# Layer-0 causal masking for the row maxima, moved from mask matmuls on the tensor engine into the vector engine's reduction

A Trainium2 kernel in raw Bass, reviewed for correctness before it was run.

## The reference

~~~python
import numpy as np
import jax
import jax.numpy as jnp
def _softmax(x, axis=-1):
    return jax.nn.softmax(x, axis=axis)
def _gelu(x):
    return jax.nn.gelu(x, approximate=True)
def _silu(x):
    return jax.nn.silu(x)
def _sigmoid(x):
    return jax.nn.sigmoid(x)
def _layernorm(x, axis=-1, eps=1e-05):
    m = jnp.mean(x, axis=axis, keepdims=True)
    v = jnp.var(x, axis=axis, keepdims=True)
    return (x - m) / jnp.sqrt(v + eps)
def _scatter_add(tgt, idx, src, axis=0):
    return tgt.at[idx].add(src)
def _segment_sum(src, seg, n):
    return jax.ops.segment_sum(src, seg, n)
kernel_name = 'mk_seq_preln_d2_jaxref_r8_5a2305'
def setup_inputs(seed: int=0):
    np.random.seed(seed)
    _w = jnp.asarray
    def _L0_attn_setup():
        import jax, jax.numpy as jnp
        import numpy as np
        NUM_HEADS = 16
        LAMBDA = 0.1
        HADAMARD_SCALE = 0.05
        ROPE_BASE = 10000.0
        def _rope(t):
            hd = t.shape[-1]
            S = t.shape[2]
            half = hd // 2
            inv_freq = 1.0 / ROPE_BASE ** (jnp.arange(half, dtype=jnp.float32) / half)
            ang = jnp.arange(S, dtype=jnp.float32)[:, None] * inv_freq[None, :]
            cos = jnp.cos(ang).astype(t.dtype)
            sin = jnp.sin(ang).astype(t.dtype)
            t1, t2 = (t[..., :half], t[..., half:])
            return jnp.concatenate([t1 * cos - t2 * sin, t2 * cos + t1 * sin], axis=-1)
        def _rotate_half(t):
            half = t.shape[-1] // 2
            return jnp.concatenate([-t[..., half:], t[..., :half]], axis=-1)
        key = jax.random.key(seed)
        ks = jax.random.split(key, 6)
        B, S, D = (2, 256, 128)
        scale = 1.0 / np.sqrt(D).astype(np.float32)
        x = jax.random.normal(ks[0], (B, S, D), jnp.float32)
        Wq = jax.random.normal(ks[1], (D, D), jnp.float32) * scale
        Wk = jax.random.normal(ks[2], (D, D), jnp.float32) * scale
        Wv = jax.random.normal(ks[3], (D, D), jnp.float32) * scale
        Wo = jax.random.normal(ks[4], (D, D), jnp.float32) * scale
        gate_w = jax.random.normal(ks[5], (D // NUM_HEADS,), jnp.float32) * 0.01
        return {'x': x, 'Wq': Wq, 'Wk': Wk, 'Wv': Wv, 'Wo': Wo, 'gate_w': gate_w}
    _L0_attn_in = _L0_attn_setup()
    def _L0_ffn_setup():
        import jax, jax.numpy as jnp
        import numpy as np
        HIDDEN = 128
        INTER = 512
        key = jax.random.key(seed)
        k1, k2, k3, k4, k5 = jax.random.split(key, 5)
        hidden_states = jax.random.normal(k1, (4, 256, HIDDEN), dtype=jnp.float32)
        W1 = jax.random.normal(k2, (HIDDEN, INTER), dtype=jnp.float32) * (1.0 / np.sqrt(HIDDEN))
        b1 = jax.random.normal(k3, (INTER,), dtype=jnp.float32) * 0.02
        W2 = jax.random.normal(k4, (INTER, HIDDEN), dtype=jnp.float32) * (1.0 / np.sqrt(INTER))
        b2 = jax.random.normal(k5, (HIDDEN,), dtype=jnp.float32) * 0.02
        return {'hidden_states': hidden_states, 'W1': W1, 'b1': b1, 'W2': W2, 'b2': b2}
    _L0_ffn_in = _L0_ffn_setup()
    def _L1_attn_setup():
        import jax, jax.numpy as jnp
        import numpy as np
        import math
        H = 16
        EPS = 1e-05
        key = jax.random.key(seed)
        ks = jax.random.split(key, 4)
        B, T, D = (2, 256, 128)
        s = 1.0 / math.sqrt(D)
        return {'x': jax.random.normal(ks[0], (B, T, D), dtype=jnp.float32), 'ln_g': jnp.ones((D,), jnp.float32), 'ln_b': jnp.zeros((D,), jnp.float32), 'Wq': jax.random.normal(ks[1], (D, D), jnp.float32) * s, 'bq': jnp.zeros((D,), jnp.float32), 'Wk': jax.random.normal(ks[2], (D, D), jnp.float32) * s, 'bk': jnp.zeros((D,), jnp.float32), 'Wv': jax.random.normal(ks[3], (D, D), jnp.float32) * s, 'bv': jnp.zeros((D,), jnp.float32)}
    _L1_attn_in = _L1_attn_setup()
    def _L1_ffn_setup():
        import jax, jax.numpy as jnp
        import numpy as np
        DIM = 128
        HIDDEN = 384
        SCALE = 1.0 / 127.0
        def _dequant(w_int, dtype):
            return w_int.astype(dtype) * jnp.asarray(SCALE, dtype)
        key = jax.random.key(seed)
        k_x, k_g, k_u, k_d = jax.random.split(key, 4)
        x = jax.random.normal(k_x, (4, 256, DIM), dtype=jnp.float32)
        w_gate = jax.random.randint(k_g, (HIDDEN, DIM), -127, 128, dtype=jnp.int32)
        w_up = jax.random.randint(k_u, (HIDDEN, DIM), -127, 128, dtype=jnp.int32)
        w_down = jax.random.randint(k_d, (DIM, HIDDEN), -127, 128, dtype=jnp.int32)
        return {'x': x, 'w_gate': w_gate, 'w_up': w_up, 'w_down': w_down}
    _L1_ffn_in = _L1_ffn_setup()
    _d = {'L0_attn_x': _L0_attn_in['x'], 'L0_attn_Wq': _L0_attn_in['Wq'], 'L0_attn_Wk': _L0_attn_in['Wk'], 'L0_attn_Wv': _L0_attn_in['Wv'], 'L0_attn_Wo': _L0_attn_in['Wo'], 'L0_attn_gate_w': _L0_attn_in['gate_w'], 'L0_ffn_W1': _L0_ffn_in['W1'], 'L0_ffn_b1': _L0_ffn_in['b1'], 'L0_ffn_W2': _L0_ffn_in['W2'], 'L0_ffn_b2': _L0_ffn_in['b2'], 'L1_attn_ln_g': _L1_attn_in['ln_g'], 'L1_attn_ln_b': _L1_attn_in['ln_b'], 'L1_attn_Wq': _L1_attn_in['Wq'], 'L1_attn_bq': _L1_attn_in['bq'], 'L1_attn_Wk': _L1_attn_in['Wk'], 'L1_attn_bk': _L1_attn_in['bk'], 'L1_attn_Wv': _L1_attn_in['Wv'], 'L1_attn_bv': _L1_attn_in['bv'], 'L1_ffn_w_gate': _L1_ffn_in['w_gate'], 'L1_ffn_w_up': _L1_ffn_in['w_up'], 'L1_ffn_w_down': _L1_ffn_in['w_down']}
    _x0 = _d['L0_attn_x']
    _d['L0_attn_x'] = jax.random.normal(jax.random.fold_in(jax.random.key(seed), 1), (8, 256, 128), dtype=_x0.dtype)
    del _x0
    return _d
def reference(L0_attn_x, L0_attn_Wq, L0_attn_Wk, L0_attn_Wv, L0_attn_Wo, L0_attn_gate_w, L0_ffn_W1, L0_ffn_b1, L0_ffn_W2, L0_ffn_b2, L1_attn_ln_g, L1_attn_ln_b, L1_attn_Wq, L1_attn_bq, L1_attn_Wk, L1_attn_bk, L1_attn_Wv, L1_attn_bv, L1_ffn_w_gate, L1_ffn_w_up, L1_ffn_w_down):
    def _L0_attn_ref(x, Wq, Wk, Wv, Wo, gate_w):
        import jax, jax.numpy as jnp
        import numpy as np
        NUM_HEADS = 16
        LAMBDA = 0.1
        HADAMARD_SCALE = 0.05
        ROPE_BASE = 10000.0
        def _rope(t):
            hd = t.shape[-1]
            S = t.shape[2]
            half = hd // 2
            inv_freq = 1.0 / ROPE_BASE ** (jnp.arange(half, dtype=jnp.float32) / half)
            ang = jnp.arange(S, dtype=jnp.float32)[:, None] * inv_freq[None, :]
            cos = jnp.cos(ang).astype(t.dtype)
            sin = jnp.sin(ang).astype(t.dtype)
            t1, t2 = (t[..., :half], t[..., half:])
            return jnp.concatenate([t1 * cos - t2 * sin, t2 * cos + t1 * sin], axis=-1)
        def _rotate_half(t):
            half = t.shape[-1] // 2
            return jnp.concatenate([-t[..., half:], t[..., :half]], axis=-1)
        B, S, D = x.shape
        H = NUM_HEADS
        hd = D // H
        def heads(W):
            return (x @ W.T).reshape(B, S, H, hd).transpose(0, 2, 1, 3)
        Q = _rope(heads(Wq))
        K = _rope(heads(Wk))
        V = heads(Wv)
        causal = jnp.tril(jnp.ones((S, S), dtype=bool))
        inv_sqrt_d = 1.0 / jnp.sqrt(jnp.asarray(hd, x.dtype))
        def attend(q, k):
            s = (jnp.einsum('bhsd,bhtd->bhst', q, k) + LAMBDA * jnp.einsum('bhsd,bhtd->bhst', q * q, k * k)) * inv_sqrt_d
            s = jnp.where(causal, s, jnp.asarray(-1000000000.0, s.dtype))
            a = jax.nn.softmax(s, axis=-1)
            return jnp.einsum('bhst,bhtd->bhsd', a, V)
        out1 = attend(Q, K)
        out2 = attend(_rotate_half(Q), _rotate_half(K))
        out = 0.5 * (out1 + out2) + HADAMARD_SCALE * (out1 * out2) * gate_w
        out = out.transpose(0, 2, 1, 3).reshape(B, S, D)
        return out @ Wo.T
    def _L0_ffn_ref(hidden_states, W1, b1, W2, b2):
        import jax, jax.numpy as jnp
        import numpy as np
        HIDDEN = 128
        INTER = 512
        h = jax.nn.relu(jnp.einsum('bsh,hi->bsi', hidden_states, W1) + b1)
        return jnp.einsum('bsi,ih->bsh', h, W2) + b2
    def _L1_attn_ref(x, ln_g, ln_b, Wq, bq, Wk, bk, Wv, bv):
        import jax, jax.numpy as jnp
        import numpy as np
        import math
        H = 16
        EPS = 1e-05
        B, T, D = x.shape
        mu = jnp.mean(x, axis=-1, keepdims=True)
        var = jnp.mean(jnp.square(x - mu), axis=-1, keepdims=True)
        xn = (x - mu) * jax.lax.rsqrt(var + EPS) * ln_g + ln_b
        q = (xn @ Wq + bq).reshape(B, T, H, D // H)
        k = (xn @ Wk + bk).reshape(B, T, H, D // H)
        v = (xn @ Wv + bv).reshape(B, T, H, D // H)
        scale = 1.0 / math.sqrt(D // H)
        attn = jnp.einsum('bnhd,bmhd->bnmh', q, k) * scale
        w = jax.nn.softmax(attn, axis=2)
        y = jnp.einsum('bnmh,bmhd->bnhd', w, v).reshape(B, T, D)
        return y
    def _L1_ffn_ref(x, w_gate, w_up, w_down):
        import jax, jax.numpy as jnp
        import numpy as np
        DIM = 128
        HIDDEN = 384
        SCALE = 1.0 / 127.0
        def _dequant(w_int, dtype):
            return w_int.astype(dtype) * jnp.asarray(SCALE, dtype)
        wg = _dequant(w_gate, x.dtype)
        wu = _dequant(w_up, x.dtype)
        wd = _dequant(w_down, x.dtype)
        gate = jnp.einsum('bsd,hd->bsh', x, wg)
        up = jnp.einsum('bsd,hd->bsh', x, wu)
        h = jax.nn.silu(gate) * up
        return jnp.einsum('bsh,dh->bsd', h, wd)
    x = L0_attn_x
    x = x + _L0_attn_ref(_layernorm(x, axis=-1), L0_attn_Wq, L0_attn_Wk, L0_attn_Wv, L0_attn_Wo, L0_attn_gate_w)
    x = x + _L0_ffn_ref(_layernorm(x, axis=-1), L0_ffn_W1, L0_ffn_b1, L0_ffn_W2, L0_ffn_b2)
    x = x + _L1_attn_ref(_layernorm(x, axis=-1), L1_attn_ln_g, L1_attn_ln_b, L1_attn_Wq, L1_attn_bq, L1_attn_Wk, L1_attn_bk, L1_attn_Wv, L1_attn_bv)
    x = x + _L1_ffn_ref(_layernorm(x, axis=-1), L1_ffn_w_gate, L1_ffn_w_up, L1_ffn_w_down)
    return x
_drawn_inputs = setup_inputs
def setup_inputs(seed=0):
    import zlib
    import numpy as np
    out = dict(_drawn_inputs(seed))
    spreads = {'L1_attn_ln_g': (1.0, 0.2),
     'L1_attn_ln_b': (0.0, 0.1),
     'L1_attn_bq': (0.0, 0.56),
     'L1_attn_bk': (0.0, 2.0),
     'L1_attn_bv': (0.0, 0.1)}
    factors = {'L0_attn_gate_w': 200.0, 'L0_ffn_b1': 3.307}
    for name, (base, spread) in spreads.items():
        noise = np.random.default_rng([zlib.crc32(name.encode()), seed]).standard_normal(out[name].shape)
        drawn = base * np.exp(spread * noise) if base else spread * noise
        out[name] = jnp.asarray(drawn.astype(out[name].dtype))
    for name, factor in factors.items():
        out[name] = (out[name] * factor).astype(out[name].dtype)
    return out
~~~

## The kernel before

This version passed the check below.

Parts that the change does not touch are left out, as marked.

~~~python
from contextlib import ExitStack
import numpy as np
import concourse.bass as bass
from concourse import mybir
ALU = mybir.AluOpType
ACT = mybir.ActivationFunctionType
AX = mybir.AxisListType
F32 = mybir.dt.float32
F16 = mybir.dt.float16
BF16 = mybir.dt.bfloat16
I32 = mybir.dt.int32
U32 = mybir.dt.uint32
P = 128
B, S, D = 8, 256, 128
H, HD = 16, 8
TPB = S // P
INTER = 512
NI = INTER // P
HIDDEN = 384
NG = HIDDEN // P
HC = H // 2
LAM = 0.1
HADAMARD = 0.05
EPS = 1e-5
TWO_ONES = 0x3C003C00
SCALE = 1.0 / 127.0
QSCALE = 1.0 / float(np.sqrt(HD))
MROW = 96
RING = 8
ORDER = tuple((n // B, n % B) for n in range(2 * B))
NPH = len(ORDER)
PV = (6, 10, 14)
M0, M1 = 10, 1
EARLY = 4
TAIL = (("oT0", 1, 3, 6), ("zT", 1, 7, 7), ("wo", 1, 10, 6), ("xT1", 1, 15, 7), ("h0", 2, 3, 7), ("h1", 2, 5, 7),
        ("f", 2, 7, 6), ("xT2", 2, 12, 7), ("qk1", 2, 14, 6), ("v1", 3, 0, 6)), \
       (("oT1", 1, 3, 6), ("xT3", 1, 10, 6), ("gu0", 2, 3, 7), ("gu1", 2, 6, 6), ("gu2", 2, 12, 7), ("dn", 3, 0, 6))
STAGE_A = {4: dict(bn=-16, norm=-16, xT=-15, q=-13, k=-13, v=-10, rot_q=-12, rot_k=-11, sq_q=-11, sq_k=-10, hi=-9, lo=-7),
# ... lines 39 to 41 left out
A_BANK = {4: (6, 6, 7, 6), 5: (6, 6, 7, 6), 6: (6, 6, 7, 6), 7: (6, 7, 6, 7)}
LOADS = {(L, b): (L * B + b - 2, "mid") for L in range(2) for b in range(2, B)}
LOADS.update({(1, 0): (4, "late"), (1, 1): (5, "late")})
def phase(i):
    return ORDER[i] if 0 <= i < NPH else (None, None)
def when(L, b):
    return ORDER.index((L, b))
def bank_uses():
    uses = []
    for b in range(EARLY):
        p = b % 2
        uses += [(-100 + 4 * b + n, k, (name, b)) for n, (name, k) in
                 enumerate((("xT0", p), ("q", 2 + 3 * p), ("k", 3 + 3 * p), ("v0", 4 + 3 * p)))]
    for b, a in STAGE_A.items():
        uses += [(a[step], k, (name, b)) for name, step, k in zip(("xT0", "q", "k", "v0"), ("xT", "q", "k", "v"), A_BANK[b])]
    for i in range(NPH):
        uses += [(H * (i - 1) + M0, 7, ("mr0", i)), (H * i + M1, 7, ("mr1", i))]
        L, b = ORDER[i]
        uses += [(H * (i + off) + s, k, (name, b)) for name, off, s, k in TAIL[L]]
    place, count = {}, [0] * 8
    for _, k, name in sorted(uses):
        count[k] += 1
        place[name] = (k, count[k])
    return place, count
def head_of_slot(s):
    return 2 * (4 * (s // 8) + s % 4) + (s % 8) // 4
def program(nc, x, w0, tab, small, w1, wint, ident, masks, out):
    with ExitStack() as ctx:
        def sb(name, shape, dt=F32):
            return ctx.enter_context(nc.sbuf_tensor(name, shape, dt))
        def sem(name):
            return ctx.enter_context(nc.semaphore(name))
        scr = [nc.dram_tensor("scr0", [B, 2, 4, P, S], F16, kind="Internal").ap(),
               nc.dram_tensor("scr1", [B, 2, 2, P, S], F16, kind="Internal").ap()]
        NS = [4, 2]
        xs = sb("xs", [P, B * TPB, D])
        W0 = sb("W0", [P, 6 * D + INTER + NI * D])
        TAB = sb("TAB", [P, 2, 2 * S])
        SM = sb("SM", [P, 4 * D + NI + 5])
        W1 = sb("W1", [P, 3 * D])
        WI = sb("WI", [P, 3 * HIDDEN], I32)
        IDF = sb("IDF", [P, P])
        MSF = sb("MSF", [P, 3, P])
        MSK = sb("MSK", [P, 3, P], BF16)
        WGU = sb("WGU", [P, 2 * HIDDEN], F16)
        WD = sb("WD", [P, NG, D])
        wq, wrq, wk, wrk, wv, wo = [W0[:, n * D:(n + 1) * D] for n in range(6)]
        wi1 = W0[:, 6 * D:6 * D + INTER]
        wi2 = W0[:, 6 * D + INTER:].rearrange("p (n d) -> p n d", n=NI)
        gate_row, b2_row, bv_row = [SM[:, n * D:(n + 1) * D] for n in range(3)]
        b1_col = SM[:, 4 * D:4 * D + NI]
        g_col, b_col, bq_col, bk_col, bqs_col = [SM[:, 4 * D + NI + n:4 * D + NI + n + 1] for n in range(5)]
        EPSC = sb("EPSC", [P, 3, TPB])
        NMN = sb("NMN", [P, 4, 2, TPB])
        ZO = sb("ZO", [P, 2])
        STAT = sb("STAT", [P, 4, 2, TPB, 6])
        MV = sb("MV", [P, 4, 2, TPB, 2])
        VE = sb("VE", [P, 4, 2, TPB])
        RS = sb("RS", [P, 4, 2, TPB])
        HOLD = sb("HOLD", [P, 1])
        HELD = sb("HELD", [P, H])
        HELN = sb("HELN", [P, 4, 2])
        XN = [[sb(f"XN{n}{p}", [P, TPB, D]) for p in range(2)] for n in range(4)]
        XT = [[sb(f"XT{n}{p}", [P, S]) for p in range(2)] for n in range(3)]
        XHL = [sb(f"XHL{p}", [P, 2, S], F16) for p in range(2)]
        TQ = [sb(f"TQ{p}", [P, 2, 2 * S]) for p in range(2)]
        QR = [sb(f"QR{p}", [P, 2, 2, S]) for p in range(2)]
        PR = [sb(f"PR{p}", [P, 2, 4, S], F16) for p in range(2)]
        QR1 = [sb(f"QR1{p}", [P, 2, S]) for p in range(2)]
        PR1 = [sb(f"PR1{p}", [P, 2, 2, S], F16) for p in range(2)]
        VA = sb("VA", [P, B * TPB, D])
        VP = [sb(f"VP{p}", [P, TPB, H * 32]) for p in range(2)]
        QS = [[sb(f"QS{L}{p}", [P, H, S], F16) for p in range(2)] for L in range(2)]
        KS = [[sb(f"KS{L}{p}", [P, H, S], F16) for p in range(2)] for L in range(2)]
        PB = sb("PB", [P, RING, 2 * S])
        NM = [sb(f"NM{p}", [P, H, 3]) for p in range(2)]
        NMB = [sb(f"NMB{p}", [P, H]) for p in range(2)]
        MT = [[sb(f"MT{p}{c}", [HC, S], F16) for c in range(2)] for p in range(2)]
        OT = [[sb(f"OT{p}{c}", [P, S]) for c in range(2)] for p in range(2)]
        REC = sb("REC", [P, 16, 2])
        Y = sb("Y", [P, TPB * D])
        ZG = sb("ZG", [P, TPB * D])
        Z = sb("Z", [P, TPB * D])
        ZT = sb("ZT", [P, S])
        HR = sb("HR", [P, NI, S])
        TH = [sb(f"TH{j}", [P, S]) for j in range(NG)]
        GA = [sb(f"GA{j}", [P, S]) for j in range(2)]
        HG = sb("HG", [P, NG, S])
        bank = [ctx.enter_context(nc.psum_tensor(f"bank{n}", [P, 512], F32)) for n in range(8)]
        SB_, TB_, VB_ = bank[0:3], bank[3:5], bank[5]
        place, used = bank_uses()
        s_x = [sem(f"x_loaded_{n}") for n in range(4)]
        s_id, s_wqk, s_wv, s_tab = sem("identity_loaded"), sem("w0_qk_loaded"), sem("w0_v_loaded"), sem("rope_tables_loaded")
        s_msf, s_sm, s_w0 = sem("masks_loaded"), sem("small_loaded"), sem("rest_of_w0_loaded")
        s_w1, s_wi = sem("w1_loaded"), sem("wint_loaded")
        s_out = sem("out_stored")
        s_fill = [sem(f"bank{k}_filled") for k in range(8)]
        s_free = [sem(f"bank{k}_emptied") for k in range(8)]
        s_init = [[sem(f"stacks_cleared_{L}{p}") for p in range(2)] for L in range(2)]
        s_ones = [sem("stack_ones_0"), sem("stack_ones_1")]
        s_vz = sem("v_spread_cleared")
        s_v1 = sem("v_spread_ones")
        s_msk = sem("masks_narrowed")
        s_prep = sem("small_prepared")
        s_wprep = sem("weights_prepared")
        s_eps = sem("constants_set")
        s_zo = sem("zero_and_one")
        s_var = [sem(f"variance_{n}") for n in range(4)]
        s_stat = [sem(f"half_stats_{n}") for n in range(4)]
        s_rstd = [sem(f"rstd_{n}") for n in range(4)]
        s_xd = sem("normed_0_first")
        s_xn = [sem(f"normed_{n}") for n in range(4)]
        s_rot = sem("rope_sums")
        s_sq = sem("rope_squares")
        s_hi, s_lo = sem("hi_0"), sem("lo_0")
        s_scr = [[sem(f"scratch_{L}{p}") for p in range(2)] for L in range(2)]
        s_hi1, s_lo1 = sem("hi_1"), sem("lo_1")
        s_st = [[[sem(f"stack_{L}{p}{c}") for c in range(2)] for p in range(2)] for L in range(2)]
        s_s, s_mx = sem("scores"), sem("maxima")
        s_mb = sem("maxima_merged")
        s_mi = [sem(f"maxima_in_{c}") for c in range(2)]
        s_t, s_e, s_cut = sem("shifted_scores"), sem("probs"), sem("probs_masked")
        s_vp, s_pv, s_o = sem("v_spread"), sem("pv_groups"), sem("o_evacuated")
        s_rec = [sem(f"o_reciprocals_{L}") for L in range(2)]
        s_zg, s_z, s_zt = sem("gate_part"), sem("gated"), sem("gatedT")
        s_xb = sem("x_plus_b2")
        s_res = sem("x_plus_attention_1")
        s_hr = sem("ffn0_hidden")
        s_xhi = sem("normedT_3_hi")
        s_th, s_ga = sem("gate_tanh"), sem("gate_silu")
        block = ctx.enter_context(nc.Block())
        def filled(name, b):
            k, n = place[name, b]
            return s_fill[k], n
        def emptied(name, b):
            k, n = place[name, b]
            return s_free[k], n
        def empties(name, b):
            return s_free[place[name, b][0]], 1
        def psum(name, b):
            return bank[place[name, b][0]]
        def xt_(b):
            return xs[:, b * TPB:(b + 1) * TPB, :]
        def va_(b):
            return VA[:, b * TPB:(b + 1) * TPB, :]
        def halves(t):
            return t[:, 0:S].rearrange("q (t d) -> q t d", t=TPB)
        def row(r):
            return r.rearrange("q (o d) -> q o d", o=1).to_broadcast([P, TPB, D])
        @block.sync
        def _(sp):
            x_tiles = x.rearrange("b (t p) d -> p (b t) d", p=P)
            def load_x(n, lo, hi):
                sp.dma_start(xs[:, lo * TPB:hi * TPB], x_tiles[:, lo * TPB:hi * TPB]).then_inc(s_x[n], 16)
            load_x(0, 0, 1)
            sp.dma_start(IDF[:, :], ident).then_inc(s_id, 16)
            sp.dma_start(W0[:, 0:4 * D], w0[:, 0:4 * D]).then_inc(s_wqk, 16)
            load_x(1, 1, 2)
            sp.dma_start(TAB[:, :, :], tab).then_inc(s_tab, 16)
            sp.dma_start(W0[:, 4 * D:5 * D], w0[:, 4 * D:5 * D]).then_inc(s_wv, 16)
            load_x(2, 2, 4)
            sp.dma_start(MSF[:, :, :], masks).then_inc(s_msf, 16)
            load_x(3, 4, 8)
            sp.dma_start(SM[:, :], small).then_inc(s_sm, 16)
# ... lines 206 to 208 left out
            def load_stack(L, b, c):
                p, R = b % 2, NS[L] * HD
                h = R // 2
                cs = slice(HC * c, HC * (c + 1))
                if b < 2:
                    sp.wait_ge(s_init[L][p], 4 if L else 2)
                    sp.wait_ge(s_ones[L], p + 1)
                else:
                    sp.wait_ge(s_t, H * when(L, b - 2) + HC * (c + 1))
                sp.wait_ge(s_scr[L][p], 32 * (b // 2 + 1))
                sq, sk = [scr[L][b:b + 1, n].rearrange("o s (d h) t -> (o s d) h t", h=H) for n in range(2)]
                for dst, src in ((QS[L][p][0:R, cs], sq[:, cs]), (QS[L][p][R:R + h, cs], sq[0:h, cs]),
                                 (KS[L][p][0:h, cs], sk[0:h, cs]), (KS[L][p][h:h + R, cs], sk[:, cs])):
                    sp.dma_start(dst, src).then_inc(s_st[L][p][c], 16)
            def store0(b):
# ... lines 224 to 232 left out
            def load_max(i, c):
                L, b = ORDER[i]
                sp.wait_ge(*emptied(f"mr{c}", i))
                sp.dma_start(QS[L][b % 2][MROW:MROW + 1, HC * c:HC * (c + 1), :], MT[i % 2][c][:, :]).then_inc(s_mi[c], 16)
            def store_out(b):
                sp.wait_ge(*emptied("dn", b))
# ... lines 239 to 274 left out
        def _(pool):
# ... lines 276 to 281 left out
            def rstd(n, b):
                p, chain = b % 2, s_rstd[n]
                pool.wait_ge(s_var[n], b + 1)
                pool.tensor_tensor(VE[:, n, p], MV[:, n, p, :, 1], EPSC[:, 0], ALU.add).then_inc(chain, 1)
                pool.tensor_tensor(NMN[:, n, p], MV[:, n, p, :, 0], EPSC[:, 2], ALU.mult).then_inc(chain, 1)
                pool.wait_ge(chain, 3 * b + 2)
                pool.tensor_tensor(RS[:, n, p], VE[:, n, p], EPSC[:, 1], ALU.pow).then_inc(chain, 1)
            def norm(n, b):
# ... lines 290 to 292 left out
                for t in range(TPB):
                    ins = pool.tensor_scalar(XN[n][p][:, t], xs[:, b * TPB + t], NMN[:, n, p, t:t + 1],
                                             RS[:, n, p, t:t + 1], ALU.add, ALU.mult)
                ins.then_inc(s_xn[n], 1)
            def rotate(b, n):
# ... lines 298 to 300 left out
                p = b % 2
                pool.tensor_tensor(QR[p][:, n, 0], TQ[p][:, n, 0:S], TQ[p][:, n, S:2 * S], ALU.add).then_inc(s_rot, 1)
            def spread_v(i):
                L, b = ORDER[i]
                pool.wait_ge(*emptied(f"v{L}", b))
                if i >= 2:
# ... lines 307 to 312 left out
            def cut(i, s):
                pool.wait_ge(s_e, H * i + s + 1)
                pool.tensor_tensor(HELD[:, s:s + 1], EPSC[:, 0, 0:1], EPSC[:, 0, 0:1], ALU.add)
                r = s % RING
                pr = PB[:, r - 1:r + 1].rearrange("q u (n k) -> q (u n) k", n=2)[:, :, 0:P]
# ... lines 318 to 333 left out
            for i in range(-1, NPH + 3):
                L0, L1, L2 = [phase(i - n)[0] for n in range(3)]
                b1, b2 = [phase(i - n)[1] for n in (1, 2)]
                for s in range(H):
                    if L0 == 0 and s % 2 == 1:
                        cut(i, s)
                    if s == 4 and L1 == 1:
                        pool.wait_ge(*emptied("oT1", b1))
                        pool.tensor_tensor(xt_(b1), xt_(b1), halves(Y), ALU.add).then_inc(s_res, 1)
                    if s == 3 and L1 == 0:
                        pool.wait_ge(*emptied("oT0", b1))
# ... lines 345 to 353 left out
                    if s == 12 and L1 == 0:
                        pool.wait_ge(s_xn[1], b1 + 1)
                        pool.tensor_tensor(xt_(b1), xt_(b1), row(b2_row), ALU.add).then_inc(s_xb, 1)
                    for b, a in STAGE_A.items():
                        if a["norm"] == H * i + s:
# ... lines 359 to 362 left out
                    if i == -1 and s in (7, 13):
                        pool.wait_ge(*((s_vp, 1) if s == 7 else (s_xn[0], 3)))
                        pool.memset(KS[1][s // 13][MROW:P].bitcast(U32), TWO_ONES).then_inc(s_ones[1], 1)
                        pool.wait_ge(s_ones[1], s // 13 + 1)
        @block.scalar
        def _(act):
# ... lines 369 to 378 left out
            def square(b, n):
                p = b % 2
                act.wait_ge(s_rot, 2 * b + n + 1)
                act.activation(QR[p][:, n, 1], QR[p][:, n, 0], ACT.Square,
                               scale=float(np.sqrt(LAM / QSCALE)) if n == 0 else 1.0).then_inc(s_sq, 1)
            def copy_v(b):
                act.wait_ge(*filled("v0", b))
# ... lines 386 to 406 left out
            def exp(i, s):
                act.wait_ge(s_t, H * i + s + 1)
                if 4 * i + s // 4 >= 2:
                    act.wait_ge(s_pv, 4 * i + s // 4 - 1)
                n = 384 if ORDER[i][0] == 0 else 512
                act.activation(PB[:, s % RING, 0:n], TB_[s % 2][:, 0:n], ACT.Exp).then_inc(s_e, 1)
            def row_max(i, c):
                act.wait_ge(*filled(f"mr{c}", i))
                act.copy(MT[i % 2][c][:, :], psum(f"mr{c}", i)[0:HC, 0:S]).then_inc(*empties(f"mr{c}", i))
            def evac_o(i, c):
                act.wait_ge(s_pv, 4 * i + 2 * c + 2)
                act.copy(OT[i % 2][c][:, :], VB_[:, 0:S]).then_inc(s_o, 1)
            for i in range(-1, NPH + 3):
                L1, L2 = [phase(i - n)[0] for n in (1, 2)]
                b1, b2 = [phase(i - n)[1] for n in (1, 2)]
                for s in range(H):
# ... lines 423 to 476 left out
                    if i == -1 and s in (2, 6, 9, 12):
                        n = (2, 6, 9, 12).index(s)
                        cs = slice(HC * (n % 2), HC * (n % 2 + 1))
                        clear(QS[1][n // 2][:, cs], s_init[1][n // 2])
                    if i in (0, 1) and s in (6, 12):
                        cs = slice(HC * (s // 12), HC * (s // 12 + 1))
                        clear(KS[1][i][0:MROW, cs], s_init[1][i])
        @block.vector
        def _(dve):
# ... lines 486 to 501 left out
                dve.wait_ge(s_rstd[0], 3 * b + 3)
                for t in range(TPB):
                    ins = dve.tensor_scalar(XN[0][p][:, t], xs[:, b * TPB + t], MV[:, 0, p, t, 0:1], RS[:, 0, p, t:t + 1],
                                            ALU.subtract, ALU.mult)
                ins.then_inc(s_xd, 1)
            def product(b, n):
                p, name = b % 2, "qk"[n]
                dve.wait_ge(*filled(name, b))
                dve.tensor_tensor(TQ[p][:, n], psum(name, b)[:, :], TAB[:, n], ALU.mult).then_inc(*empties(name, b))
            def low(b):
                p = b % 2
                for n in range(2):
                    dve.wait_ge(s_hi, 2 * b + n + 1)
                    dve.tensor_tensor(PR[p][:, n, 2:4], QR[p][:, n], PR[p][:, n, 0:2], ALU.subtract).then_inc(s_lo, 1)
            dve.wait_ge(s_x[0], 16)
            variance(0, 0)
            dve.memset(KS[0][1][0:MROW, 0:HC].bitcast(U32), 0)
            normalise(0)
            dve.wait_ge(s_x[1], 16)
            variance(0, 1)
            normalise(1)
            dve.memset(KS[0][1][0:MROW, HC:H].bitcast(U32), 0).then_inc(s_init[0][1], 1)
            dve.wait_ge(s_tab, 16)
            for n in range(2):
                product(0, n)
            dve.wait_ge(s_x[2], 16)
            variance(0, 2)
            normalise(2)
            for n in range(2):
                product(1, n)
            low(0)
            variance(0, 3)
            normalise(3)
            for n in range(2):
                product(2, n)
            low(1)
            dve.wait_ge(s_msf, 16)
            dve.tensor_copy(MSK[:, :, :], MSF[:, :, :]).then_inc(s_msk, 1)
            for n in range(2):
                product(3, n)
            low(2)
            low(3)
            def maximum(i, s):
                g = H * i + s
                n, w = (3, 384) if ORDER[i][0] == 0 else (2, 512)
                dve.wait_ge(s_s, g + 1)
                dve.tensor_reduce(NM[i % 2][:, s, 0:n], SB_[g % 3][:, 0:w].rearrange("q (n k) -> q n k", n=n),
                                  AX.X, ALU.max, negate=True).then_inc(s_mx, 1)
                if ORDER[i][0] == 0 and s % HC == HC - 1:
                    dve.wait_ge(s_mx, g + 1)
                    cs = slice(s + 1 - HC, s + 1)
                    dve.tensor_tensor(NMB[i % 2][:, cs], NM[i % 2][:, cs, 1], NM[i % 2][:, cs, 2], ALU.min).then_inc(s_mb, 1)
            def norm_o(L, c):
                o = psum(f"oT{L}", c)[:, :].rearrange("q (n r) -> q n r", r=32)
                dve.wait_ge(*filled(f"oT{L}", c))
                dve.reciprocal(REC[:, :, :], o[:, :, 16:18]).then_inc(s_rec[L], 1)
                dve.wait_ge(s_rec[L], c + 1)
                dve.tensor_tensor(Y[:, :].rearrange("q (n e d) -> q n e d", e=2, d=HD),
                                  o[:, :, 0:16].rearrange("q n (e d) -> q n e d", e=2),
                                  REC[:, :, :].rearrange("q n (e o) -> q n e o", o=1).to_broadcast([P, 16, 2, HD]),
                                  ALU.mult).then_inc(*empties(f"oT{L}", c))
            def add_stream(name, c):
                dve.wait_ge(*filled(name, c))
                dve.tensor_tensor(xt_(c), xt_(c), halves(psum(name, c)), ALU.add).then_inc(*empties(name, c))
            def hidden(c, j):
                m = psum(f"gu{j}", c)
                dve.wait_ge(s_th, NG * c + j + 1)
                dve.scalar_tensor_tensor(out=GA[j % 2][:, :], in0=TH[j][:, :], scalar=1.0, in1=m[:, 0:S],
                                         op0=ALU.add, op1=ALU.mult).then_inc(s_ga, 1)
                dve.wait_ge(s_ga, NG * c + j + 1)
                dve.tensor_tensor(HG[:, j], GA[j % 2][:, :], m[:, S:2 * S], ALU.mult).then_inc(*empties(f"gu{j}", c))
            for i in range(-1, NPH + 3):
                L1, L2, L3 = [phase(i - n)[0] for n in (1, 2, 3)]
                b1, b2, b3 = [phase(i - n)[1] for n in (1, 2, 3)]
                for s in range(H):
                    if i + 1 < NPH:
                        maximum(i + 1, s)
                    if s == 0 and L3 == 0:
                        p = b3 % 2
                        dve.wait_ge(*filled("v1", b3))
                        dve.tensor_tensor(va_(b3), halves(psum("v1", b3)), row(bv_row), ALU.add).then_inc(*empties("v1", b3))
                        dve.wait_ge(s_hi1, b3 + 1)
                        dve.tensor_tensor(PR1[p][:, :, 1], QR1[p][:, :, :], PR1[p][:, :, 0], ALU.subtract).then_inc(s_lo1, 1)
                    if s == 0 and L3 == 1:
                        add_stream("dn", b3)
                    if s == 3 and L1 is not None:
                        norm_o(L1, b1)
                    if s == 5 and L1 == 0:
                        dve.wait_ge(s_zg, b1 + 1)
                        dve.scalar_tensor_tensor(out=Z[:, :], in0=ZG[:, :], scalar=1.0, in1=Y[:, :],
                                                 op0=ALU.add, op1=ALU.mult).then_inc(s_z, 1)
                    if s == 5 and L1 == 1:
                        dve.wait_ge(s_res, b1 + 1)
# ... lines 595 to 635 left out
        def _(pe):
            count = [0] * 8
            def into(name, b):
# ... lines 639 to 643 left out
                return bank[k]
            def fills(name, b):
                return s_fill[place[name, b][0]], 1
            def norm_t(name, n, b):
                m = into(name, b)
                for t in range(TPB):
                    ins = pe.transpose(m[:, t * P:(t + 1) * P], XN[n][b % 2][:, t], IDF[:, :])
                ins.then_inc(*fills(name, b))
            def norm_t0(b):
                if b < EARLY:
                    pe.wait_ge(s_xd, b + 1)
                else:
                    pe.wait_ge(s_xn[0], b + 1 - EARLY)
                norm_t("xT0", 0, b)
            def project(b, n):
                pe.wait_ge(*emptied("xT0", b))
                m = into("qk"[n], b)
                for half, w in enumerate(((wq, wrq), (wk, wrk))[n]):
                    ins = pe.matmul(m[:, half * S:(half + 1) * S], w, XT[0][b % 2][:, :], start=True, stop=True)
                ins.then_inc(*fills("qk"[n], b))
            def project_v(b):
                m = into("v0", b)
                for t in range(TPB):
                    ins = pe.matmul(m[:, t * D:(t + 1) * D], XT[0][b % 2][:, t * P:(t + 1) * P], wv, start=True, stop=True)
                ins.then_inc(*fills("v0", b))
            pe.wait_ge(s_id, 16)
            norm_t0(0)
            pe.wait_ge(s_wqk, 16)
            for b in range(EARLY):
                for n in range(2):
                    project(b, n)
                if b + 1 < EARLY:
                    norm_t0(b + 1)
                if b == 0:
                    pe.wait_ge(s_wv, 16)
                project_v(b)
            pe.wait_ge(s_msk, 1)
            for k in range(3):
                pe.wait_ge(s_free[k], used[k])
            def scores(i, s):
                (L, b), g = ORDER[i], H * i + s
                p = b % 2
                if s % HC == 0:
                    pe.wait_ge(s_st[L][p][s // HC], 64 * (b // 2 + 1))
                if g >= 3:
                    pe.wait_ge(s_mx, g - 2)
                q, k, o = QS[L][p][0:MROW, s], KS[L][p][0:MROW, s], SB_[g % 3]
                if L == 0:
                    pe.matmul(o[:, 0:P], MSK[:, 0], MSK[:, 1], start=True, stop=True)
                    pe.matmul(o[:, 0:P], q[:, 0:P], k[:, 0:P], start=False, stop=True, skip_group_check=True)
                    pe.matmul(o[:, 2 * P:3 * P], MSK[:, 0], MSK[:, 1], start=True, stop=True, skip_group_check=True)
                    ins = pe.matmul(o[:, P:3 * P], q[:, P:2 * P], k[:, :], start=False, stop=True,
                                    skip_group_check=True)
                else:
                    pe.matmul(o[:, 0:S], q[:, 0:P], k[:, :], start=True, stop=True)
                    ins = pe.matmul(o[:, S:2 * S], q[:, P:2 * P], k[:, :], start=True, stop=True)
                ins.then_inc(s_s, 1)
            def max_rows(i, c):
                L, b = ORDER[i]
                if L == 0:
                    pe.wait_ge(s_mb, 2 * b + c + 1)
                else:
                    pe.wait_ge(s_mx, H * i + HC * (c + 1))
                m = into(f"mr{c}", i)
                cs = slice(HC * c, HC * (c + 1))
                pe.transpose(m[0:HC, 0:P], NM[i % 2][:, cs, 0], IDF[:, :])
                pe.transpose(m[0:HC, P:2 * P], NMB[i % 2][:, cs] if L == 0 else NM[i % 2][:, cs, 1],
                             IDF[:, :]).then_inc(*fills(f"mr{c}", i))
            def shifted(i, s):
                (L, b), g = ORDER[i], H * i + s
                if s % HC == 0:
                    pe.wait_ge(s_mi[s // HC], 16 * (i + 1))
                if g >= 2:
                    pe.wait_ge(s_e, g - 1)
                q, k, o = QS[L][b % 2][:, s], KS[L][b % 2][:, s], TB_[s % 2]
                pe.matmul(o[:, 0:S], k[:, 0:P], q[:, :], start=True, stop=True)
                if L == 0:
                    ins = pe.matmul(o[:, S:S + P], k[:, P:2 * P], q[:, P:2 * P], start=True, stop=True)
                else:
                    ins = pe.matmul(o[:, S:2 * S], k[:, P:2 * P], q[:, :], start=True, stop=True)
                ins.then_inc(s_t, 1)
            def pv(i, g):
                L, b = ORDER[i]
                if L == 0:
                    pe.wait_ge(s_cut, HC * b + 2 * g + 2)
                else:
                    pe.wait_ge(s_e, H * i + 4 * g + 4)
                if g == 0:
                    pe.wait_ge(s_vp, i + 1)
                if g % 2 == 0 and 2 * i + g // 2 > 0:
                    pe.wait_ge(s_o, 2 * i + g // 2)
                for kt in range(TPB):
                    for j in range(4):
                        s = 4 * g + j
                        v = VP[i % 2][:, kt, 32 * (8 * (g // 2) + 2 * j + g % 2):][:, 0:32]
                        pr = PB[:, s % RING]
                        if L == 0 and kt == 1:
                            o, pr = VB_[32 * j:32 * j + 32, P:S], pr[:, S:S + P]
                        else:
                            o, pr = VB_[32 * j:32 * j + 32, 0:S], pr[:, kt * S:(kt + 1) * S]
                        ins = pe.matmul(o, v, pr, start=(g % 2 == 0 and kt == 0), stop=True, skip_group_check=True)
                ins.then_inc(s_pv, 1)
            def turn_o(L, c):
                i = when(L, c)
                pe.wait_ge(s_o, 2 * i + 2)
                m = into(f"oT{L}", c)
                for t in range(TPB):
                    for k in range(2):
                        ins = pe.transpose(m[:, (2 * t + k) * P:(2 * t + k + 1) * P],
                                           OT[i % 2][k][:, t * P:(t + 1) * P], IDF[:, :])
                ins.then_inc(*fills(f"oT{L}", c))
            def turn_z(c):
                pe.wait_ge(s_z, c + 1)
                m = into("zT", c)
                for t in range(TPB):
                    ins = pe.transpose(m[:, t * P:(t + 1) * P], Z[:, t * D:(t + 1) * D], IDF[:, :])
                ins.then_inc(*fills("zT", c))
            def project_o(c):
                pe.wait_ge(*emptied("zT", c))
                m = into("wo", c)
                for t in range(TPB):
                    ins = pe.matmul(m[:, t * D:(t + 1) * D], ZT[:, t * P:(t + 1) * P], wo, start=True, stop=True)
                ins.then_inc(*fills("wo", c))
            def ffn0_in(c, h):
                pe.wait_ge(*emptied("xT1", c))
                m = into(f"h{h}", c)
                for j in range(2):
                    n = 2 * h + j
                    ins = pe.matmul(m[:, j * S:(j + 1) * S], wi1[:, n * P:(n + 1) * P], XT[1][c % 2][:, :],
                                    start=True, stop=True)
                ins.then_inc(*fills(f"h{h}", c))
            def ffn0_out(c):
                pe.wait_ge(*emptied("h1", c))
                m = into("f", c)
                for t in range(TPB):
                    for n in range(NI):
                        ins = pe.matmul(m[:, t * D:(t + 1) * D], HR[:, n, t * P:(t + 1) * P], wi2[:, n],
                                        start=(n == 0), stop=(n == NI - 1))
                ins.then_inc(*fills("f", c))
            def project1(c):
                pe.wait_ge(*emptied("xT2", c))
                m = into("qk1", c)
                for n in range(2):
                    ins = pe.matmul(m[:, n * S:(n + 1) * S], W1[:, n * D:(n + 1) * D], XT[2][c % 2][:, :],
                                    start=True, stop=True)
                ins.then_inc(*fills("qk1", c))
            def project1_v(c):
                m = into("v1", c)
                for t in range(TPB):
                    ins = pe.matmul(m[:, t * D:(t + 1) * D], XT[2][c % 2][:, t * P:(t + 1) * P], W1[:, 2 * D:3 * D],
                                    start=True, stop=True)
                ins.then_inc(*fills("v1", c))
            def ffn1_in(c, j):
                if j == 0:
                    pe.wait_ge(*emptied("xT3", c))
                m = into(f"gu{j}", c)
                for n in range(2):
                    w = WGU[:, n * HIDDEN + j * P:n * HIDDEN + (j + 1) * P]
                    for k in range(2):
                        ins = pe.matmul(m[:, n * S:(n + 1) * S], w, XHL[c % 2][:, k], start=(k == 0), stop=(k == 1))
                ins.then_inc(*fills(f"gu{j}", c))
            def ffn1_out(c):
                pe.wait_ge(*emptied("gu2", c))
                m = into("dn", c)
                for t in range(TPB):
                    for n in range(NG):
                        ins = pe.matmul(m[:, t * D:(t + 1) * D], HG[:, n, t * P:(t + 1) * P], WD[:, n],
                                        start=(n == 0), stop=(n == NG - 1))
                ins.then_inc(*fills("dn", c))
            for i in range(-1, NPH + 3):
                L1, L2, L3 = [phase(i - n)[0] for n in (1, 2, 3)]
# ... lines 815 to 864 left out
                    for b, a in STAGE_A.items():
                        if a["xT"] == H * i + s:
                            norm_t0(b)
                        for n in range(2):
                            if a["qk"[n]] == H * i + s:
                                project(b, n)
                        if a["v"] == H * i + s:
                            project_v(b)
def _program_inputs(inputs):
    a = {k: np.asarray(v) for k, v in inputs.items()}
    heads = np.array([head_of_slot(s) for s in range(H)])
    feat = (np.arange(HD)[:, None] + HD * heads[None, :]).reshape(-1)
    rot = ((np.arange(HD)[:, None] + HD // 2) % HD + HD * heads[None, :]).reshape(-1)
    half = HD // 2
    inv = (1.0 / 10000.0 ** (np.arange(half, dtype=np.float32) / np.float32(half))).astype(np.float32)
    ang = np.arange(S, dtype=np.float32)[:, None] * inv[None, :]
    j = np.arange(P) // H
    cos = np.cos(ang).astype(np.float32).T[j % half]
    sin = np.sin(ang).astype(np.float32).T[j % half] * np.where(j < half, -1, 1).astype(np.float32)[:, None]
    qs = np.float32(QSCALE)
    tab = np.stack([np.concatenate([cos * qs, sin * qs], 1), np.concatenate([cos, sin], 1)], 1)
    c = np.ascontiguousarray
    w0 = np.concatenate([a["L0_attn_Wq"][feat].T, a["L0_attn_Wq"][rot].T, a["L0_attn_Wk"][feat].T,
                         a["L0_attn_Wk"][rot].T, a["L0_attn_Wv"].T, a["L0_attn_Wo"].T, a["L0_ffn_W1"],
                         a["L0_ffn_W2"].reshape(NI, P, D).transpose(1, 0, 2).reshape(P, NI * D)], 1)
    def rows(v):
        return np.broadcast_to(v[None, :], (P, D))
    def col(v):
        return v.reshape(-1, P).T
    small = np.concatenate([rows(np.tile(a["L0_attn_gate_w"], H)), rows(a["L0_ffn_b2"]), rows(a["L1_attn_bv"]),
                            rows(a["L1_attn_bv"]), col(a["L0_ffn_b1"]), col(a["L1_attn_ln_g"]), col(a["L1_attn_ln_b"]),
                            col(a["L1_attn_bq"][feat]), col(a["L1_attn_bk"][feat]), col(a["L1_attn_bk"][feat])], 1)
    w1 = np.concatenate([a["L1_attn_Wq"][:, feat], a["L1_attn_Wk"][:, feat], a["L1_attn_Wv"]], 1)
    wint = np.concatenate([a["L1_ffn_w_gate"].T, a["L1_ffn_w_up"].T,
                           a["L1_ffn_w_down"].T.reshape(NG, P, D).transpose(1, 0, 2).reshape(P, NG * D)], 1)
    upper = np.triu(np.ones((P, P), np.float32), 1) * np.float32(-1e30)
    masks = np.stack([np.eye(P, dtype=np.float32), upper, upper.T], 1)
    return {"x": c(a["L0_attn_x"]), "w0": c(w0), "tab": c(tab), "small": c(small), "w1": c(w1), "wint": c(wint),
            "ident": np.eye(P, dtype=np.float32), "masks": c(masks)}
def kernel(**inputs):
    from concourse import bacc
    from concourse.bass_utils import run_bass_kernel_spmd
    nc = bacc.Bacc("TRN2", target_bir_lowering=False, num_devices=1)
    arrays = _program_inputs(inputs)
    args = {n: nc.dram_tensor(f"in_{n}", v.shape, mybir.dt.from_np(v.dtype), kind="ExternalInput").ap()
            for n, v in arrays.items()}
    out = nc.dram_tensor("out_x", (B, S, D), F32, kind="ExternalOutput").ap()
    program(nc, *args.values(), out)
    r = run_bass_kernel_spmd(nc, [{f"in_{n}": v for n, v in arrays.items()}], core_ids=[0])
    return r.results[0]["out_x"]
~~~

## The change

For the causal layer, the row maximum of each head's scores needs the upper triangle excluded. The tensor engine used to add the mask to PSUM with two extra matmuls per head, and the vector engine then reduced three blocks and merged two of them. Now the tensor engine writes plain scores, and the vector engine adds an fp32 mask, negates and takes the minimum in one fused `tensor_tensor_reduce` per query tile, with the elementwise result going to a throwaway bf16 ring. This drops two matmuls per head, the narrowed masks, the merge step and two semaphores.

~~~diff
--- before.py
+++ after.py
@@ -80,10 +80,10 @@
         SM = sb("SM", [P, 4 * D + NI + 5])
         W1 = sb("W1", [P, 3 * D])
         WI = sb("WI", [P, 3 * HIDDEN], I32)
         IDF = sb("IDF", [P, P])
-        MSF = sb("MSF", [P, 3, P])
-        MSK = sb("MSK", [P, 3, P], BF16)
+        MSF = sb("MSF", [P, 2, P])
+        JUNK = sb("JUNK", [P, 3, 3, P], BF16)
         WGU = sb("WGU", [P, 2 * HIDDEN], F16)
         WD = sb("WD", [P, NG, D])
         wq, wrq, wk, wrk, wv, wo = [W0[:, n * D:(n + 1) * D] for n in range(6)]
         wi1 = W0[:, 6 * D:6 * D + INTER]
@@ -113,10 +113,9 @@
         VP = [sb(f"VP{p}", [P, TPB, H * 32]) for p in range(2)]
         QS = [[sb(f"QS{L}{p}", [P, H, S], F16) for p in range(2)] for L in range(2)]
         KS = [[sb(f"KS{L}{p}", [P, H, S], F16) for p in range(2)] for L in range(2)]
         PB = sb("PB", [P, RING, 2 * S])
-        NM = [sb(f"NM{p}", [P, H, 3]) for p in range(2)]
-        NMB = [sb(f"NMB{p}", [P, H]) for p in range(2)]
+        NM = [sb(f"NM{p}", [P, H, 2]) for p in range(2)]
         MT = [[sb(f"MT{p}{c}", [HC, S], F16) for c in range(2)] for p in range(2)]
         OT = [[sb(f"OT{p}{c}", [P, S]) for c in range(2)] for p in range(2)]
         REC = sb("REC", [P, 16, 2])
         Y = sb("Y", [P, TPB * D])
@@ -140,9 +139,8 @@
         s_init = [[sem(f"stacks_cleared_{L}{p}") for p in range(2)] for L in range(2)]
         s_ones = [sem("stack_ones_0"), sem("stack_ones_1")]
         s_vz = sem("v_spread_cleared")
         s_v1 = sem("v_spread_ones")
-        s_msk = sem("masks_narrowed")
         s_prep = sem("small_prepared")
         s_wprep = sem("weights_prepared")
         s_eps = sem("constants_set")
         s_zo = sem("zero_and_one")
@@ -157,9 +155,8 @@
         s_scr = [[sem(f"scratch_{L}{p}") for p in range(2)] for L in range(2)]
         s_hi1, s_lo1 = sem("hi_1"), sem("lo_1")
         s_st = [[[sem(f"stack_{L}{p}{c}") for c in range(2)] for p in range(2)] for L in range(2)]
         s_s, s_mx = sem("scores"), sem("maxima")
-        s_mb = sem("maxima_merged")
         s_mi = [sem(f"maxima_in_{c}") for c in range(2)]
         s_t, s_e, s_cut = sem("shifted_scores"), sem("probs"), sem("probs_masked")
         s_vp, s_pv, s_o = sem("v_spread"), sem("pv_groups"), sem("o_evacuated")
         s_rec = [sem(f"o_reciprocals_{L}") for L in range(2)]
@@ -534,24 +531,25 @@
             normalise(3)
             for n in range(2):
                 product(2, n)
             low(1)
-            dve.wait_ge(s_msf, 16)
-            dve.tensor_copy(MSK[:, :, :], MSF[:, :, :]).then_inc(s_msk, 1)
             for n in range(2):
                 product(3, n)
             low(2)
             low(3)
+            dve.wait_ge(s_msf, 16)
             def maximum(i, s):
                 g = H * i + s
-                n, w = (3, 384) if ORDER[i][0] == 0 else (2, 512)
+                m, o = NM[i % 2], SB_[g % 3]
                 dve.wait_ge(s_s, g + 1)
-                dve.tensor_reduce(NM[i % 2][:, s, 0:n], SB_[g % 3][:, 0:w].rearrange("q (n k) -> q n k", n=n),
-                                  AX.X, ALU.max, negate=True).then_inc(s_mx, 1)
-                if ORDER[i][0] == 0 and s % HC == HC - 1:
-                    dve.wait_ge(s_mx, g + 1)
-                    cs = slice(s + 1 - HC, s + 1)
-                    dve.tensor_tensor(NMB[i % 2][:, cs], NM[i % 2][:, cs, 1], NM[i % 2][:, cs, 2], ALU.min).then_inc(s_mb, 1)
+                if ORDER[i][0] == 0:
+                    dve.tensor_tensor_reduce(JUNK[:, g % 3, 0], o[:, 0:P], MSF[:, 1], -1.0, 3e38, ALU.add, ALU.min,
+                                             accum_out=m[:, s, 0:1])
+                    dve.tensor_tensor_reduce(JUNK[:, g % 3, 1:3], o[:, P:3 * P].rearrange("q (n k) -> q n k", n=2), MSF[:, :], -1.0,
+                                             3e38, ALU.add, ALU.min, accum_out=m[:, s, 1:2]).then_inc(s_mx, 1)
+                else:
+                    dve.tensor_reduce(m[:, s, 0:2], o[:, :].rearrange("q (n k) -> q n k", n=2), AX.X, ALU.max,
+                                      negate=True).then_inc(s_mx, 1)
             def norm_o(L, c):
                 o = psum(f"oT{L}", c)[:, :].rearrange("q (n r) -> q n r", r=32)
                 dve.wait_ge(*filled(f"oT{L}", c))
                 dve.reciprocal(REC[:, :, :], o[:, :, 16:18]).then_inc(s_rec[L], 1)
@@ -676,9 +674,8 @@
                     norm_t0(b + 1)
                 if b == 0:
                     pe.wait_ge(s_wv, 16)
                 project_v(b)
-            pe.wait_ge(s_msk, 1)
             for k in range(3):
                 pe.wait_ge(s_free[k], used[k])
             def scores(i, s):
                 (L, b), g = ORDER[i], H * i + s
@@ -688,28 +685,21 @@
                 if g >= 3:
                     pe.wait_ge(s_mx, g - 2)
                 q, k, o = QS[L][p][0:MROW, s], KS[L][p][0:MROW, s], SB_[g % 3]
                 if L == 0:
-                    pe.matmul(o[:, 0:P], MSK[:, 0], MSK[:, 1], start=True, stop=True)
-                    pe.matmul(o[:, 0:P], q[:, 0:P], k[:, 0:P], start=False, stop=True, skip_group_check=True)
-                    pe.matmul(o[:, 2 * P:3 * P], MSK[:, 0], MSK[:, 1], start=True, stop=True, skip_group_check=True)
-                    ins = pe.matmul(o[:, P:3 * P], q[:, P:2 * P], k[:, :], start=False, stop=True,
-                                    skip_group_check=True)
+                    pe.matmul(o[:, 0:P], q[:, 0:P], k[:, 0:P], start=True, stop=True)
+                    ins = pe.matmul(o[:, P:3 * P], q[:, P:2 * P], k[:, :], start=True, stop=True)
                 else:
                     pe.matmul(o[:, 0:S], q[:, 0:P], k[:, :], start=True, stop=True)
                     ins = pe.matmul(o[:, S:2 * S], q[:, P:2 * P], k[:, :], start=True, stop=True)
                 ins.then_inc(s_s, 1)
             def max_rows(i, c):
                 L, b = ORDER[i]
-                if L == 0:
-                    pe.wait_ge(s_mb, 2 * b + c + 1)
-                else:
-                    pe.wait_ge(s_mx, H * i + HC * (c + 1))
+                pe.wait_ge(s_mx, H * i + HC * (c + 1))
                 m = into(f"mr{c}", i)
                 cs = slice(HC * c, HC * (c + 1))
                 pe.transpose(m[0:HC, 0:P], NM[i % 2][:, cs, 0], IDF[:, :])
-                pe.transpose(m[0:HC, P:2 * P], NMB[i % 2][:, cs] if L == 0 else NM[i % 2][:, cs, 1],
-                             IDF[:, :]).then_inc(*fills(f"mr{c}", i))
+                pe.transpose(m[0:HC, P:2 * P], NM[i % 2][:, cs, 1], IDF[:, :]).then_inc(*fills(f"mr{c}", i))
             def shifted(i, s):
                 (L, b), g = ORDER[i], H * i + s
                 if s % HC == 0:
                     pe.wait_ge(s_mi[s // HC], 16 * (i + 1))
@@ -897,9 +887,9 @@
     w1 = np.concatenate([a["L1_attn_Wq"][:, feat], a["L1_attn_Wk"][:, feat], a["L1_attn_Wv"]], 1)
     wint = np.concatenate([a["L1_ffn_w_gate"].T, a["L1_ffn_w_up"].T,
                            a["L1_ffn_w_down"].T.reshape(NG, P, D).transpose(1, 0, 2).reshape(P, NG * D)], 1)
     upper = np.triu(np.ones((P, P), np.float32), 1) * np.float32(-1e30)
-    masks = np.stack([np.eye(P, dtype=np.float32), upper, upper.T], 1)
+    masks = np.stack([np.zeros((P, P), np.float32), upper], 1)
     return {"x": c(a["L0_attn_x"]), "w0": c(w0), "tab": c(tab), "small": c(small), "w1": c(w1), "wint": c(wint),
             "ident": np.eye(P, dtype=np.float32), "masks": c(masks)}
 def kernel(**inputs):
     from concourse import bacc
~~~

## The check

The check is the build for the chip, then a run in the instruction-level simulator with its race detector on. The run must end, and the outputs must be finite and agree with the reference within bounds. The ways it can end:

A. it passes
B. a data race: two accesses to the same memory (SBUF, PSUM or DRAM) that nothing orders, a PSUM bank conflict among them
C. a semaphore race: a wait that different increments can meet, or an increment or clear that is not ordered with a wait and can change what the wait sees
D. deadlock or hang: instructions wait on each other for ever, whether the build finds the cycle, the simulator stops, or the run times out
E. NaN or inf turns up in an output or on the way
F. wrong values: finite, but they differ from the reference by more than the check allows
G. a read of memory that was never written or still holds another tile's data, or an access out of bounds
H. the build refuses the kernel: no space, an operand or instruction that the hardware rules do not allow, or a check of the builder such as low-precision accumulation
I. the chip stops the program with an error

## The review, before the run

**Mask contents.** `masks` is now `np.stack([zeros, upper], 1)` with shape [P, 2, P], which matches `MSF`. `upper[q, k]` is -1e30 where k > q. Query tile 0 uses `o[:, 0:P]` with `MSF[:, 1]`. Query tile 1 uses `o[:, P:3 * P]` viewed as [P, 2, P] with `MSF[:, :]`: the first key tile gets zero and the second gets the triangle. That is the old mask. The third old plane, `upper.T`, has no visible reader.

**Arithmetic.** The minimum over -(score + mask), started at 3e38, is the negated masked maximum. Masked entries become +1e30, finite in fp32 and in bf16. Every row has its diagonal unmasked, so the result is a real score before `MT` narrows it to fp16. If the accumulator took bf16-rounded values, only the softmax shift would move. It cancels between the probabilities and the row sums.

**PSUM scores.** Both matmuls now use `start=True, stop=True` on disjoint columns, 0:128 and 128:384. The second start clears written bits over the bank but not the data, and nothing accumulates afterwards. The layer-1 branch already relies on the same pattern. Every column the vector engine reads has been written.

**Score bank reuse.** `scores` waits `pe.wait_ge(s_mx, g - 2)`, so maximum g-3 has finished. Only the second `tensor_tensor_reduce` increments `s_mx`, and it follows the first on one in-order engine. `normalise` already covers two writes with one increment in this way.

**`JUNK`.** Only the vector engine touches it. Slot `g % 3` was last written at g-3. `dve.wait_ge(s_s, g + 1)` follows a PE instruction that itself waited for `s_mx >= g - 2`, so this write-after-write is ordered by semaphores. Within one g, the slices 0 and 1:3 are disjoint.

**`NM`.** The two accumulators land in columns 0 and 1 of [P, H, 2]. `max_rows` waits `s_mx >= H * i + HC * (c + 1)`. There is one increment per head, so the wait covers exactly the heads it transposes, as layer 1 already did. Reuse by phase i+2 is safe: those writes wait on scores that PE issues after `max_rows(i, 1)`. The old same-engine read for `NMB` is gone, and its wait went with it.

**Removed waits.** PE no longer reads a mask, so dropping `s_msk` exposes no read. `dve.wait_ge(s_msf, 16)` now precedes the first maximum. The mask DMA sits among start-up loads with no wait shown before it. The `s_free` waits that protect banks 0–2 remain. No new cycle is likely: of the scores, the `s_mx` wait needs only ones PE has already issued.

**Operand rules.** One tensor input is in PSUM and one in SBUF, which satisfies the limit on the Trainium skill's page "PSUM — Partial Sum Buffer". The output is in SBUF, so bf16 is legal there. With one SBUF tensor input, the different-quadrant hazard cannot arise.

**Space.** `JUNK` adds 2304 bytes per partition. The smaller `MSF`, the removed `MSK` and the smaller maxima buffers give back 1536, a net 768. All tensors come to about 205.8 KB against roughly 213 KB usable (the skill's "SBUF — State Buffer"). Alignment padding fits in the difference.

**Least trusted place.** It is the form of `tensor_tensor_reduce(..., -1.0, 3e38, ALU.add, ALU.min, accum_out=...)`. The argument order must be scale, initial value, op0, op1. The scale must apply after the add. One accumulator must cover both free dimensions of the [P, 2, P] call. If the scale applied before the add, -1e30 would win the minimum and overflow fp16. A builder restriction on the reduce op or on the bf16 output is also possible. The order resembles the `tensor_scalar` calls in this file, and the initial value 3e38 with `min` fits the intended reading.

Chances: A 0.76, B 0.04, C 0.01, D 0.02, E 0.03, F 0.04, G 0.01, H 0.08, I 0.01.

Forecast: A

## The result

The version passed the check. It also gave the right result on a Trainium2 chip.

## An earlier try

An earlier version of this change failed with a data race:

~~~text
RaceCondition: Single-core race (core 0)
WRITE(JUNK) without proper synchronization with prior op WRITE(JUNK) which is DVE instruction #50, but this WRITE is only synchronized with DVE instructions through #45.
Prior Instruction I-2306 : DVE TENSOR_TENSOR_REDUCE_ADD_MIN wait:S[scores]>=1 out=[dt.float32@JUNK_set:[[256, 128], [1, 128]], dt.float32@NM0_set:[[32, 128], [1, 1]]] in=[dt.float32@bank0_set:[[512, 128], [1, 128]], dt.float32@MSF_set+128:[[256, 128], [1, 128]], 300000000000000000000000000000000000000, -1] isa_opcode=174 verify=True op_name=TENSOR_TENSOR_REDUCE_ADD_MIN rd1_en=True subdim=0 shape=CustomDveShape.TTSS imm2=0.0 row=1 perf_max=0 stateful=False 
Current Instruction I-2307 : DVE TENSOR_TENSOR_REDUCE_ADD_MIN out=[dt.float32@JUNK_set:[[256, 128], [1, 256]], dt.float32@NM0_set+1:[[32, 128], [1, 1]]] in=[dt.float32@bank0_set+128:[[512, 128], [1, 256]], dt.float32@MSF_set:[[256, 128], [1, 256]], 300000000000000000000000000000000000000, -1] isa_opcode=174 verify=True op_name=TENSOR_TENSOR_REDUCE_ADD_MIN rd1_en=True subdim=0 shape=CustomDveShape.TTSS imm2=0.0 row=1 perf_max=0 stateful=False 
~~~

From that version to this one:

~~~diff
--- before.py
+++ after.py
@@ -76,19 +76,19 @@
         NS = [4, 2]
         xs = sb("xs", [P, B * TPB, D])
         W0 = sb("W0", [P, 6 * D + INTER + NI * D])
         TAB = sb("TAB", [P, 2, 2 * S])
         SM = sb("SM", [P, 4 * D + NI + 5])
         W1 = sb("W1", [P, 3 * D])
         WI = sb("WI", [P, 3 * HIDDEN], I32)
         IDF = sb("IDF", [P, P])
         MSF = sb("MSF", [P, 2, P])
-        JUNK = sb("JUNK", [P, 2, P])
+        JUNK = sb("JUNK", [P, 3, 3, P], BF16)
         WGU = sb("WGU", [P, 2 * HIDDEN], F16)
         WD = sb("WD", [P, NG, D])
         wq, wrq, wk, wrk, wv, wo = [W0[:, n * D:(n + 1) * D] for n in range(6)]
         wi1 = W0[:, 6 * D:6 * D + INTER]
         wi2 = W0[:, 6 * D + INTER:].rearrange("p (n d) -> p n d", n=NI)
         gate_row, b2_row, bv_row = [SM[:, n * D:(n + 1) * D] for n in range(3)]
         b1_col = SM[:, 4 * D:4 * D + NI]
         g_col, b_col, bq_col, bk_col, bqs_col = [SM[:, 4 * D + NI + n:4 * D + NI + n + 1] for n in range(5)]
         EPSC = sb("EPSC", [P, 3, TPB])
@@ -536,21 +536,21 @@
                 product(3, n)
             low(2)
             low(3)
             dve.wait_ge(s_msf, 16)
             def maximum(i, s):
                 g = H * i + s
                 m, o = NM[i % 2], SB_[g % 3]
                 dve.wait_ge(s_s, g + 1)
                 if ORDER[i][0] == 0:
-                    dve.tensor_tensor_reduce(JUNK[:, 0], o[:, 0:P], MSF[:, 1], -1.0, 3e38, ALU.add, ALU.min,
+                    dve.tensor_tensor_reduce(JUNK[:, g % 3, 0], o[:, 0:P], MSF[:, 1], -1.0, 3e38, ALU.add, ALU.min,
                                              accum_out=m[:, s, 0:1])
-                    dve.tensor_tensor_reduce(JUNK[:, :], o[:, P:3 * P].rearrange("q (n k) -> q n k", n=2), MSF[:, :], -1.0,
+                    dve.tensor_tensor_reduce(JUNK[:, g % 3, 1:3], o[:, P:3 * P].rearrange("q (n k) -> q n k", n=2), MSF[:, :], -1.0,
                                              3e38, ALU.add, ALU.min, accum_out=m[:, s, 1:2]).then_inc(s_mx, 1)
                 else:
                     dve.tensor_reduce(m[:, s, 0:2], o[:, :].rearrange("q (n k) -> q n k", n=2), AX.X, ALU.max,
                                       negate=True).then_inc(s_mx, 1)
             def norm_o(L, c):
                 o = psum(f"oT{L}", c)[:, :].rearrange("q (n r) -> q n r", r=32)
                 dve.wait_ge(*filled(f"oT{L}", c))
                 dve.reciprocal(REC[:, :, :], o[:, :, 16:18]).then_inc(s_rec[L], 1)
                 dve.wait_ge(s_rec[L], c + 1)
~~~

## Why

**The throwaway output decides the case.** In the earlier try `JUNK` was `[P, 2, P]`. The first reduce of a head wrote `JUNK[:, 0]` and the second wrote `JUNK[:, :]`, which contains it. The message shows this at g = 0, since the prior instruction waits `S[scores]>=1`. Both outputs start at `JUNK_set`, 128 elements and then 256, and the second instruction carries no wait. The detector reports the second write as synchronized only through DVE instruction #45, while the first is #50. Being on one engine in program order did not count as ordering for it.

**Inside one head** this version writes `JUNK[:, g % 3, 0]` and `JUNK[:, g % 3, 1:3]`. The slices are disjoint, so nothing needs ordering.

**Across heads** slot `g % 3` was last written at g - 3. `scores` for g runs after `pe.wait_ge(s_mx, g - 2)`, which means maxima 0 to g - 3 are complete. The vector engine then waits `dve.wait_ge(s_s, g + 1)`. The wait that protects the score banks therefore also protects `JUNK`, and three is the smallest number of slots that fits it. With `g % 2` the previous writer would be g - 2, which that chain does not cover; a race report would be expected wherever no other wait intervenes (not run).

**One increment for two reduces.** `s_mx` rises only on the second reduce. It stands for both reads of `SB_[g % 3]` and both columns of `NM`. On the first reduce it would release the bank to PE at g + 3, and `NM` column 1 to `max_rows`, too early (not run). The count stays one per head, so `pe.wait_ge(s_mx, H * i + HC * (c + 1))` holds in both layers. The accumulators land at `NM0_set` and `NM0_set+1`, one element each, so they do not overlap.

**The accumulator covers both key blocks.** The message prints the second call's input as `[[512, 128], [1, 256]]` from `bank0_set+128`. The [P, 2, P] view has folded to 256 contiguous elements with one result.

**The arithmetic.** The result must be min(-(score + mask)). Had -1.0 scaled the score before the mask was added, the minimum would be near -1e30 in every row with a masked key. `MT` is F16 and could not hold it as a finite value. The passing outputs rule that out for this build.

**Scores in PSUM.** Both matmuls start afresh on columns 0:128 and 128:384. The second start clears accumulation flags but not data, and nothing accumulates later. Had both kept `start=False` after the mask matmuls were removed, they could have added onto old scores in the reused bank (not run).

**The mask load and removed waits.** `dve.wait_ge(s_msf, 16)` stands before the first `maximum`. PE reads no mask, so `s_msk` guarded nothing that remains. The `s_free` waits on banks 0 to 2 are still there.

**What is not settled.** The check is weak on the exact maximum: a moderately different shift cancels in the softmax, so a small error there could stay hidden. Within a layer the printed code orders the reuse of `NM`: `scores` of phase i + 2 waits for a stack load, `load_stack` waits on `s_t` of phase i, and `shifted` of phase i waited on `s_mi`, which follows the transposes of `NM`. At the change of layer the first two stack loads have no `s_t` wait, and the PE loop that places `max_rows` against those `scores` is left out above, so there the reuse rests on the passing run. No run shows whether three slots without the bf16 narrowing would also pass.

## On a chip

The version also gave the right result on a Trainium2 chip, so the fused reduce and its operands work there; no printed line reads `JUNK`, so that result says nothing about its write ordering, for which the race detector is the evidence. The Trainium skill's page "VectorE: DVE Perf Modes" says program order alone does not make a same-engine read-after-write safe, so one correct run is not proof for a dependency that lacks a semaphore. Whether repeated runs with other timing agree: nothing shown.

## The review in hindsight

The forecast was right. The deciding step is the `JUNK` paragraph: it names the previous writer of slot `g % 3` as g - 3, follows `dve.wait_ge(s_s, g + 1)` back to PE's `s_mx >= g - 2`, and adds "Within one g, the slices 0 and 1:3 are disjoint". That last sentence is the property whose lack the earlier try's message reports; that try also reused one slot for every head. The space estimate also holds: the net growth of 768 bytes and the total near 205.8 KB follow from the declarations.

There is one real weakness. The review closed its least trusted place with "The order resembles the `tensor_scalar` calls in this file". The printed ones pass two scalars, each used by its own op, so the likeness does not show that one scalar is a scale applied after the add and the other a starting value. The review kept 0.08 for a refusal and 0.04 for wrong values there, which was fair. What settles the order of scale and add is the run: as the review's own text says, a scale before the add would have overflowed the fp16 row, and the outputs came out finite and correct.

## What to carry to other kernels

When a fused reduction also produces an elementwise output nobody reads, treat that scratch as a real buffer: two overlapping writes on one engine with no semaphore between them were reported as a race. Make the writes of one trip disjoint, and give the scratch enough slots that the previous writer of each slot is one that an existing cross-engine wait covers. Here the three-bank score ring, with its wait on `g - 2`, orders a three-slot scratch without any new semaphore. When one increment stands for several instructions of one in-order compute engine, an increment on any but the last of them comes too early; DMAs need not complete in issue order, so this does not carry over to them as it stands.
